# A change to a kernel

A Trainium2 kernel in raw Bass. Each change is traced through the code before it is run; then its result is given, and at the end why.

## The inputs

The reference program's inputs, by name, type and shape:

~~~text
x: float32 [64, 32, 256]
itok_B_1_198: int32 [64]
itok_B_0_7: int32 [64]
itok_B_0_6: int32 [64]
itok_B_0_15: int32 [64]
L0_cond_weights: float32 [200, 32, 32]
L0_attn_Wq: float32 [2048, 256]
L0_attn_Wk: float32 [2048, 256]
L0_attn_Wv: float32 [2048, 256]
L0_attn_Wg: float32 [2048, 256]
L0_attn_Wo: float32 [256, 2048]
L0_attn_Ws1: float32 [16, 256]
L0_attn_Ws2: float32 [1024, 16]
L0_attn_bs2: float32 [1024]
L0_attn_g_norm_weight: float32 [128]
L0_cond2_Wg: float32 [256, 1024]
L0_cond2_Wu: float32 [256, 1024]
L0_cond2_Wd: float32 [1024, 256]
L0_cond2_Ag: float32 [8, 256, 16]
L0_cond2_Bg: float32 [8, 16, 1024]
L0_cond2_Au: float32 [8, 256, 16]
L0_cond2_Bu: float32 [8, 16, 1024]
L0_cond2_Ad: float32 [8, 1024, 16]
L0_cond2_Bd: float32 [8, 16, 256]
L0_ffn_w1: float32 [682, 256]
L0_ffn_w3: float32 [682, 256]
L0_ffn_w2: float32 [256, 682]
L1_cond_W: float32 [256, 256]
L1_cond_A: float32 [8, 16, 256]
L1_cond_Bm: float32 [8, 256, 16]
L1_cond_scalings: float32 [8]
L1_attn_W_qkv: float32 [256, 768]
L1_attn_b_qkv: float32 [768]
L1_attn_W_dense: float32 [256, 256]
L1_attn_b_dense: float32 [256]
L1_cond2_W: float32 [16, 256, 256]
L1_cond2_b: float32 [16, 256]
L1_ffn_w_gate_up: float32 [1408, 256]
L1_ffn_w_down: float32 [256, 704]
~~~

## The kernel

This version passes the check below. Parts that the changes do not touch are left out, as marked.

~~~python
from contextlib import ExitStack
import concourse.bass as bass
from concourse import mybir
from concourse.bass import ds
F32 = mybir.dt.float32
F32R = mybir.dt.float32r
BF16 = mybir.dt.bfloat16
I32 = mybir.dt.int32
ALU = mybir.AluOpType
ACT = mybir.ActivationFunctionType
AX = mybir.AxisListType
P = 128
B, T, D = 64, 32, 256
BPG = P // T
# ... lines 15 to 17 left out
HQ = 4
NQ = H0 // HQ
QW = HQ * DK
SW = HQ * M0
RS = 16
RQ = 32
RW = 3 * RQ
STEPS = NQ * G
SLICE = KD * 4 * QW // G
RING = 2
PARTS = 4
LEAD = G + 1
CLAMP = 32.0
RMS_EPS = 1e-5
def attention0(nc, k, xres, x, cond, wcond, w_slices, wo, ws1, ws2b, ucol, gnorm, rope_cos, rope_sin, maskA, mask01):
    with ExitStack() as ctx:
        sb, psum, sem = k.tools(ctx)
        ident = k.ident
        TW = T * T
        WIDE = KD * 4 * QW
        PART = WIDE // PARTS
        QUAD = 4
        TOK = QUAD * P
        LAST = STEPS - 1
        hs_hi = sb("hs_hi", [P, KD, G * P], F32R)
        hs_lo = sb("hs_lo", [P, KD, G * P], F32R)
        uT = sb("uT", [RW, G * P], F32R)
        w_raw = sb("w_raw", [P, RING, SLICE])
        w_hi = sb("w_hi", [P, 2, WIDE], F32R)
        w_lo = sb("w_lo", [P, 2, WIDE], F32R)
        w_o = sb("w_o", [P, 2, HQ, D])
        w_s1 = sb("w_s1", [P, KD, RW])
        s1_hi = sb("s1_hi", [P, KD, RW], F32R)
# ... lines 51 to 58 stand in the diff
        u_col = sb("u_col", [RW, 1])
        turned = sb("turned", [P, 2, 2, 2, 2, TOK])
        flat = turned[:, :, :, :, :, :].rearrange("p b n a s t -> p (b n a s t)")
        bd = flat[:, 0:G * P].rearrange("p (g r) -> p g r", g=G)
        w_raw0 = [flat[:, 8 * TOK + j * PART:8 * TOK + (j + 1) * PART] for j in range(PARTS)]
        t1c, t1s, t2c, t2s = [sb(n, [P, TOK]) for n in ("t1c", "t1s", "t2c", "t2s")]
        v_s = sb("v_s", [P, 2, QW])
# ... lines 66 to 71 stand in the diff
        ok = sb("ok", [P, SW])
        ex = sb("ex", [P, SW])
        exz = sb("exz", [P, SW])
        mn = sb("mn", [P, HQ])
        sm = sb("sm", [P, HQ])
        sme = sb("sme", [P, HQ])
        pT_s = sb("pT_s", [P, SW])
        sq = sb("sq", [P, QW])
        ms = sb("ms", [P, HQ])
        mse = sb("mse", [P, HQ])
        mhalf = sb("mhalf", [P, HQ])
        rstd = sb("rstd", [P, HQ])
        og = sb("og", [P, QW])
        ogT_s = sb("ogT_s", [P, QW])
        PJ = [psum(f"PJ{i}", [P, QW]) for i in range(2)]
        TA = psum("TA", [P, QW])
        TB = psum("TB", [P, QW])
        AW = psum("AW", [P, QW])
        SC = psum("SC", [P, QW])
        OE = psum("OE", [P, QW])
        OO = psum("OO", [P, QW])
        chosen = v_s[0:B, :, :].rearrange("p s n -> p (s n)")
        s2_raw = [t2c[0:RW, :], t2s[0:RW, :]]
        products = [(t1c, t1s, t2c, t2s), (masked, og, sq, ogT_s)]
        scratch = nc.dram_tensor("chosen_rows", (B, TW), F32, kind="Internal").ap()
        def heads(ap, n=HQ):
            return ap.rearrange("p (h d) -> p h d", h=n)
        def pairs(ap):
            return ap.rearrange("p (a e d) -> p a e d", a=HQ // 2, e=2)
        def evens(bank):
            return bank[:, 0:2 * P].rearrange("p (a d) -> p a d", a=2)
        def twice(mask):
            return mask[:, :].unsqueeze(1).to_broadcast([P, 2, P])
        def turn_of(j):
            q = j // QUAD
            kind, pair = j % QUAD // 2, j % 2
            return q, q // QUAD % 2, kind, pair, slice(q % QUAD * TOK, (q % QUAD + 1) * TOK)
        def banks_of(j):
            return (PJ[0], PJ[1]) if j >= QUAD or j % 2 == 0 else (TA, TB)
        def products_of(j):
            return products[0 if j >= QUAD else j % 2]
        WO_AT = 4 + RING
        TURNS = QUAD * (STEPS // QUAD)
        ld = sem("ld")
        x_in = sem("x_in")
        idx_in, row_in, row_out, bd_zero, bd_in, wo_in = [sem(n) for n in "idx_in row_in row_out bd_zero bd_in wo_in".split()]
        u_high, s2_in, s2_first, s2_second = [sem(n) for n in "u_high s2_in s2_first s2_second".split()]
        w0_second, x_more = sem("w0_second"), sem("x_more")
        s1_in, s1_first, s1_second = [sem(n) for n in "s1_in s1_first s1_second".split()]
        hsT_mm, hs_first, hs_second = sem("hsT_mm"), sem("hs_first"), sem("hs_second")
        uT_mm = sem("uT_mm")
        uT_ev = sem("uT_ev")
        consts = sem("consts")
        wo_scaled = sem("wo_scaled")
        w0_in = [sem(f"w0_in{j}") for j in range(PARTS)]
        w_next = [sem("w_next_even"), sem("w_next_odd")]
        w_first, w_second = sem("w_first"), sem("w_second")
        x1_mm, x2_mm, v_mm, g_mm = sem("x1_mm"), sem("x2_mm"), sem("v_mm"), sem("g_mm")
        x1_cos, x1_sin, x2_cos, x2_sin, qk_add = [sem(n) for n in "x1_cos x1_sin x2_cos x2_sin qk_add".split()]
        s_mm, cum_mm = sem("s_mm"), sem("cum_mm")
        esT_tr, pT_tr, ogT_tr = [sem(n) for n in ("esT_tr", "pT_tr", "ogT_tr")]
# ... lines 133 to 138 stand in the diff
        w2_mm, w2_mask = sem("w2_mm"), sem("w2_mask")
        o_mm, o_sq, o_ms, o_eps, o_rstd, o_gate, o_norm = [
            sem(n) for n in ("o_mm", "o_sq", "o_ms", "o_eps", "o_rstd", "o_gate", "o_norm")]
        g_tanh, g_silu = sem("g_tanh"), sem("g_silu")
        y_mm, y_add = sem("y_mm"), sem("y_add")
        block = ctx.enter_context(nc.Block())
        LOADS = 6
        @block.sync
        def _(sp):
            sp.dma_start(idx_i[:, :], cond.unsqueeze(1)).then_inc(idx_in, 16)
            xg = x.rearrange("(g p) d -> p g d", p=P)
            sp.dma_start(w_s1[:, :, :], ws1).then_inc(s1_in, 16)
            for h in range(2):
                sp.dma_start(s2_raw[h], ws2b[:, h * QW:(h + 1) * QW]).then_inc(s2_in, 16)
            sp.dma_start(xres[:, 0:G // 2, :], xg[:, 0:G // 2, :]).then_inc(x_in, 16)
            sp.dma_start(xres[:, G // 2:G, :], xg[:, G // 2:G, :]).then_inc(x_more, 16)
            sp.wait_ge(row_in, 16)
            sp.dma_start(scratch, chosen).then_inc(row_out, 16)
            sp.wait_ge(row_out, 16)
            sp.wait_ge(bd_zero, 1)
            for b in range(BPG):
                blk = slice(b * T, (b + 1) * T)
                sp.dma_start(bd[blk, :, blk], scratch.rearrange("(g b) (a c) -> b a g c", b=BPG, a=T)[b]).then_inc(bd_in, 16)
            sp.dma_start(u_col[:, :], ucol).then_inc(ld, 16)
            for to, of in ((cosb, rope_cos), (sinb, rope_sin), (mA, maskA), (m01, mask01), (gn_col, gnorm)):
                sp.dma_start(to[:, :], of).then_inc(ld, 16)
            sp.dma_start(w_raw[:, G % RING, :], w_slices[G, :, :]).then_inc(w_next[G % RING], 16)
            sp.dma_start(w_o[:, :, :, :].rearrange("p s h d -> p (s h) d"), wo[:, 0:2 * HQ, :]).then_inc(wo_in, 16)
            for n in range(LEAD, STEPS):
                m = (n - WO_AT) // G
                if n % G == WO_AT % G and 2 <= m < NQ:
# ... lines 170 to 174 left out
        @block.gpsimd
        def _(pool):
            pool.memset(bd, 0.0).then_inc(bd_zero, 1)
            pool.wait_ge(idx_in, 16)
            pool.indirect_dma_start(chosen, None, wcond.rearrange("w a c -> w (a c)"),
                                    bass.IndirectOffsetOnAxis(ap=idx_i[:, 0:1], axis=0)).then_inc(row_in, 16)
            pool.memset(mhalf[:, :], -0.5).then_inc(consts, 1)
            pool.wait_ge(consts, 1)
            def split(n):
                slot, cols = n // G % 2, slice(n % G * SLICE, (n % G + 1) * SLICE)
                pool.wait_ge(w_first, n - G + PARTS + 1)
                pool.tensor_tensor(w_lo[:, slot, cols], w_raw[:, n % RING, :], w_hi[:, slot, cols].bitcast(F32),
                                   ALU.subtract).then_inc(w_second, 1)
            def rotate(j):
                q, _, kind, pair, _ = turn_of(j)
                to = turned[:, q % 2, kind, pair, :, :]
                if q >= 2:
                    pool.wait_ge(a_mm, QUAD * (q - 1))
                pool.wait_ge(x2_sin, j + 1)
                x1c, x1s, x2c, x2s = products_of(j)
                pool.tensor_tensor(to[:, 0, :], x1c[:, :], x2s[:, :], ALU.subtract)
                pool.tensor_tensor(to[:, 1, :], x2c[:, :], x1s[:, :], ALU.add).then_inc(qk_add, 1)
            def norm(i):
                pool.wait_ge(o_eps, i + 1)
                pool.tensor_tensor(rstd[:, :], mse[:, :], mhalf[:, :], ALU.pow).then_inc(o_rstd, 1)
                pool.wait_ge(o_rstd, i + 1)
                pool.wait_ge(o_gate, i + 1)
                pool.tensor_tensor(heads(og[:, :]), heads(og[:, :]),
                                   rstd[:, :].unsqueeze(2).to_broadcast([P, HQ, DK]), ALU.mult).then_inc(o_norm, 1)
            for j in range(PARTS // 2, PARTS):
                cols = slice(j * PART, (j + 1) * PART)
                pool.wait_ge(w_first, j + 1)
                m = pool.tensor_tensor(w_lo[:, 0, cols], w_raw0[j], w_hi[:, 0, cols].bitcast(F32), ALU.subtract)
            m.then_inc(w_second, 1)
            for j in range(QUAD):
                rotate(j)
            split(G)
            pool.wait_ge(ld, 16 * LOADS)
            pool.wait_ge(wo_in, 16)
# ... lines 214 to 219 stand in the diff
                if i >= 1:
                    norm(i - 1)
# ... lines 222 to 227 stand in the diff
                    split(LEAD + i)
                m = i // G + 1
                if i % G == 12 and 2 <= m < NQ:
                    pool.wait_ge(wo_in, 16 * m)
                    scale_out(m)
            norm(LAST)
        @block.tensor
        def _(pe):
            banks = (PJ[0], PJ[1], TA, TB, AW, SC, OE, OO)
            pe.wait_ge(x_in, 16)
            pe.wait_ge(bd_in, 16 * BPG)
            for g in range(G):
                if g == G // 2:
                    pe.wait_ge(x_more, 16)
                for c in range(KD):
                    m = pe.matmul(banks[g // 2][:, (g % 2 * KD + c) * P:(g % 2 * KD + c + 1) * P],
                                  xres[:, g, c * P:(c + 1) * P], bd[:, g, :], start=True, stop=True)
                if g % 2:
                    m.then_inc(hsT_mm, 1)
            def low_rank():
                pe.wait_ge(s1_second, 1)
                terms = [(c, w, h) for c in range(KD) for w, h in ((s1_hi, hs_hi), (s1_hi, hs_lo), (s1_lo, hs_hi))]
                for n, bank in enumerate((AW, SC, OE, OO)):
                    pe.wait_ge(hs_second, n + 5)
                    for j, (c, w, h) in enumerate(terms):
                        m = pe.matmul(bank[0:RW, :], w[:, c, :], h[:, c, n * 512:(n + 1) * 512],
                                      start=(j == 0), stop=(j == len(terms) - 1))
                    m.then_inc(uT_mm, 1)
            def quarter(j, half, done, part=slice(0, None)):
                _, slot, kind, pair, toks = turn_of(j)
                terms = [(c, w, h) for c in range(KD) for w, h in ((w_hi, hs_hi), (w_hi, hs_lo), (w_lo, hs_hi))]
                for n, (c, w, h) in list(enumerate(terms))[part]:
                    a = (kind * KD + c) * QW + (pair * 2 + half) * P
                    m = pe.matmul(banks_of(j)[half][:, :], w[:, slot, a:a + P], h[:, c, toks],
# ... lines 262 to 264 left out
            def project(i, kind, bank, done, part=slice(0, None)):
                slot, toks = i // G % 2, slice(i % G * P, (i % G + 1) * P)
                terms = [(c, h, w) for c in range(KD) for h, w in ((hs_hi, w_hi), (hs_lo, w_hi), (hs_hi, w_lo))]
                for n, (c, h, w) in list(enumerate(terms))[part]:
                    a = (kind * KD + c) * QW
                    m = pe.matmul(bank[:, :], h[:, c, toks], w[:, slot, a:a + QW], start=(n == 0), stop=(n == len(terms) - 1))
                if part.stop is None:
                    m.then_inc(done, 1)
            def x1(i):
                j = QUAD + i
                if j < TURNS:
                    pe.wait_ge(v_ev, i + 1)
                    if j >= G:
                        pe.wait_ge(w_second, j // G * G + 1 - G // 2)
                    quarter(j, 0, x1_mm)
            def x2(i, part):
                j = QUAD + i
                if j < TURNS:
                    if part.start == 0:
                        pe.wait_ge(g_silu, i + 1)
                    quarter(j, 1, x2_mm, part)
            def proj_v(i, part):
                if part.start == 0:
                    pe.wait_ge(x1_sin, min(QUAD + i, TURNS))
                    pe.wait_ge(v_ev, i)
                    pe.wait_ge(w_second, i // G * G + 1)
                project(i, 2, PJ[0], v_mm, part)
            def proj_g(i, part):
                if part.start == 0:
                    pe.wait_ge(x2_sin, min(QUAD + i, TURNS))
                    pe.wait_ge(g_silu, i)
                project(i, 3, PJ[1], g_mm, part)
            def slots(i):
                pe.wait_ge(z_rec, i * 2)
                n = i // G
# ... lines 300 to 307 stand in the diff
                m.then_inc(done, 1)
            def turn_es(i):
                pe.wait_ge(s_exp, i + 1)
                pe.wait_ge(ogT_ev, i - 1) if i >= 2 else None
                pe.wait_ge(qk_add, QUAD) if i == 0 else None
                turn(TB, es, SW // P, esT_tr)
            def scores(i):
                q, toks = i // QUAD, slice(i % QUAD * P, (i % QUAD + 1) * P)
                pe.wait_ge(qk_add, QUAD * (q + 1))
                pe.wait_ge(w2_mask, i)
                for a in range(2):
                    for s in range(2):
                        for e in range(2):
                            rows = slice(e * M0, (e + 1) * M0)
                            m = pe.matmul([AW, TA][e][:, a * P:(a + 1) * P], turned[rows, q % 2, 1, a, s, toks],
                                          turned[rows, q % 2, 0, a, s, toks], start=(s == 0), stop=(s == 1))
                m.then_inc(a_mm, 1)
            def slot_scores(i):
                pe.wait_ge(a_mask, i + 1)
                pe.wait_ge(ok_z, i)
                for h in range(HQ):
                    for b in range(BPG):
                        toks = slice(b * T, (b + 1) * T)
                        m = pe.matmul(OE[toks, h * M0:(h + 1) * M0], masked[toks, h * P + b * T:h * P + (b + 1) * T],
                                      es[toks, h * M0:(h + 1) * M0], start=True, stop=True, tile_position=(b * T, b * T))
                m.then_inc(ok_mm, 1)
            def turn_og(i):
                pe.wait_ge(esT_ev, min(i + 2, STEPS))
                pe.wait_ge(o_norm, i + 1)
                turn(TB, og, HQ, ogT_tr)
            def heads_out(i):
                pe.wait_ge(ogT_ev, i + 1)
# ... lines 340 to 345 left out
            def turn_p(i):
                pe.wait_ge(p_z, i + 1)
                turn(TA, exz, SW // P, pT_tr)
            def slot_weights(i):
                pe.wait_ge(pT_ev, i + 1)
                pe.wait_ge(esT_ev, i + 1)
                pe.wait_ge(y_add, i - 1) if i >= 2 else None
                for h in range(HQ):
                    rows, col = slice(h % 2 * M0, (h % 2 + 1) * M0), slice(h // 2 * P, (h // 2 + 1) * P)
                    m = pe.matmul([AW, TA][h % 2][:, col], esT_s[rows, col], pT_s[rows, col], start=True, stop=True)
                m.then_inc(w2_mm, 1)
            def values(i):
                pe.wait_ge(w2_mask, i + 1)
                pe.wait_ge(v_ev, i + 1)
                pe.wait_ge(o_gate, i)
                pe.wait_ge(o_sq, i)
                for h in range(HQ):
                    m = pe.matmul(OO[:, h * P:(h + 1) * P], masked[:, h * P:(h + 1) * P], v_s[:, i % 2, h * P:(h + 1) * P],
                                  start=True, stop=True)
                m.then_inc(o_mm, 1)
            A = slice(0, None)
            pe.wait_ge(w0_second, PARTS // 2)
            pe.wait_ge(hs_second, 4)
            for j in range(2):
                quarter(j, 0, x1_mm)
                quarter(j, 1, x2_mm)
            low_rank()
            for j in range(2, QUAD):
                pe.wait_ge(x1_sin, j - 1)
                quarter(j, 0, x1_mm)
                pe.wait_ge(x2_sin, j - 1)
                quarter(j, 1, x2_mm)
            pe.wait_ge(uT_ev, 4)
            pe.wait_ge(s2_second, 2)
            slots(0)
# ... lines 381 to 386 stand in the diff
                more = i < LAST
                if i >= 1:
                    values(i - 1)
                scores(i)
                x1(i)
                if more:
                    slots(i + 1)
                slot_scores(i)
                if i >= 2:
# ... lines 396 to 406 stand in the diff
                    turn_es(i + 1)
                    proj_g(i + 1, A)
            values(LAST)
            heads_out(LAST - 1)
            turn_og(LAST)
            heads_out(LAST)
        @block.scalar
        def _(act):
            def copy(out_, in_, ready, n, done):
                act.wait_ge(ready, n)
                act.activation(out_, in_, ACT.Copy).then_inc(done, 1)
            def v_out(i):
# ... lines 419 to 425 stand in the diff
            def g_t(i):
                act.wait_ge(g_mm, i + 1)
                act.wait_ge(o_gate, i - 1) if i >= 2 else None
                act.activation(gs[:, i % 2, :], PJ[1][:, :], ACT.Tanh, scale=0.5).then_inc(g_tanh, 1)
            def split(n):
                slot, cols = n // G % 2, slice(n % G * SLICE, (n % G + 1) * SLICE)
                act.wait_ge(w_next[n % RING], 16 * ((n - G) // RING + 1))
                act.activation(w_hi[:, slot, cols], w_raw[:, n % RING, :], ACT.Copy).then_inc(w_first, 1)
            for j in range(PARTS):
                part = slice(j * G // PARTS, (j + 1) * G // PARTS)
                act.dma_start(w_raw0[j].rearrange("p (g n) -> p g n", n=SLICE),
                              w_slices[part, :, :].rearrange("g p n -> p g n")).then_inc(w0_in[j], 16)
            act.wait_ge(s1_in, 16)
            act.activation(s1_hi[:, :, :], w_s1[:, :, :], ACT.Copy).then_inc(s1_first, 1)
            act.wait_ge(s2_in, 32)
            for h in range(2):
                act.activation(w_s2[:, h * QW:(h + 1) * QW], s2_raw[h], ACT.Copy).then_inc(s2_first, 1)
            def w_high(j):
                act.wait_ge(w0_in[j], 16)
                act.activation(w_hi[:, 0, j * PART:(j + 1) * PART], w_raw0[j], ACT.Copy).then_inc(w_first, 1)
            w_high(0)
            w_high(1)
            for n, bank in enumerate((PJ[0], PJ[1], TA, TB, AW, SC, OE, OO)):
                act.wait_ge(hsT_mm, n + 1)
                act.activation(hs_hi[:, :, 2 * n * P:(2 * n + 2) * P].rearrange("p c (g r) -> p g c r", g=2),
                               bank[:, :].rearrange("p (g c r) -> p g c r", g=2, c=KD), ACT.Copy).then_inc(hs_first, 1)
            w_high(2)
            w_high(3)
            act.wait_ge(ld, 16 * LOADS)
# ... lines 455 to 460 stand in the diff
            esT_out(0)
            split(G)
            def square(i):
                act.wait_ge(o_mm, i + 1)
                act.wait_ge(o_ms, i)
                act.activation(sq[:, :], OO[:, :], ACT.Square).then_inc(o_sq, 1)
            def ogT_out(i):
                act.wait_ge(y_mm, i)
                copy(ogT_s[:, :], TB[:, :], ogT_tr, i + 1, ogT_ev)
            for i in range(STEPS):
                more = i < LAST
                if i >= 1:
                    square(i - 1)
                if LEAD + i < STEPS:
                    split(LEAD + i)
                act.wait_ge(ok_min, i + 1)
                act.wait_ge(p_z, i)
                act.wait_ge(p_sum, i)
                for h in range(HQ):
                    cols = slice(h * M0, (h + 1) * M0)
                    act.activation(ex[:, cols], ok[:, cols], ACT.Exp, scale=-1.0, bias=mn[:, h:h + 1]).then_inc(ok_exp, 1)
                if more:
                    s_e(i + 1)
                act.wait_ge(w2_mm, i)
                copy(pT_s[:, :], TA[:, 0:SW], pT_tr, i + 1, pT_ev)
                if i >= 1:
                    ogT_out(i - 1)
                if more:
                    v_out(i + 1)
                    esT_out(i + 1)
                    g_t(i + 1)
            square(LAST)
            ogT_out(LAST)
        @block.vector
        def _(dve):
            dve.wait_ge(s1_first, 1)
            dve.tensor_tensor(s1_lo[:, :, :], w_s1[:, :, :], s1_hi[:, :, :].bitcast(F32), ALU.subtract).then_inc(s1_second, 1)
            low = slice(2 * RQ, RW)
            dve.wait_ge(s2_first, 2)
            for h in range(2):
                cols = slice(h * QW, (h + 1) * QW)
                dve.tensor_tensor(w_s2[low, cols], s2_raw[h][low, :], w_s2[low, cols].bitcast(F32), ALU.subtract).then_inc(s2_second, 1)
            for j in range(PARTS // 2):
                cols = slice(j * PART, (j + 1) * PART)
                dve.wait_ge(w_first, j + 1)
                dve.tensor_tensor(w_lo[:, 0, cols], w_raw0[j], w_hi[:, 0, cols].bitcast(F32), ALU.subtract).then_inc(w0_second, 1)
            for n, bank in enumerate((PJ[0], PJ[1], TA, TB, AW, SC, OE, OO)):
                dve.wait_ge(hs_first, n + 1)
                cols = slice(2 * n * P, (2 * n + 2) * P)
                dve.tensor_tensor(hs_lo[:, :, cols].rearrange("p c (g r) -> p g c r", g=2),
                                  bank[:, :].rearrange("p (g c r) -> p g c r", g=2, c=KD),
                                  hs_hi[:, :, cols].bitcast(F32).rearrange("p c (g r) -> p g c r", g=2),
# ... lines 513 to 531 stand in the diff
                dve.wait_ge(p_z, i)
                cols = slice(half * SW // 2, (half + 1) * SW // 2)
                dve.reciprocal(enz[:, cols], SC[:, SW:2 * SW][:, cols]).then_inc(z_rec, 1)
            def silu(i):
                dve.wait_ge(g_tanh, i + 1)
                dve.scalar_tensor_tensor(out=gs[:, i % 2, :], in0=gs[:, i % 2, :], scalar=1.0, in1=PJ[1][:, :],
                                         op0=ALU.add, op1=ALU.mult).then_inc(g_silu, 1)
            def y_out(i):
                dve.wait_ge(y_mm, i + 1)
                dve.tensor_tensor(xres[:, i % G, :], AW[:, 2 * P:2 * P + D], xres[:, i % G, :], ALU.add).then_inc(y_add, 1)
            def gated(i):
                dve.wait_ge(g_silu, i + 1)
                dve.wait_ge(o_sq, i + 1)
                dve.wait_ge(ogT_tr, i)
                dve.tensor_tensor(og[:, :], OO[:, :], gs[:, i % 2, :], ALU.mult).then_inc(o_gate, 1)
            def u_low(n):
                dve.wait_ge(u_high, n + 1)
                rows, cols = slice(RQ, RQ + RS), slice(n * 512, (n + 1) * 512)
                dve.tensor_tensor(uT[rows, cols], (AW, SC, OE, OO)[n][rows, :], uT[rows, cols].bitcast(F32),
                                  ALU.subtract).then_inc(uT_ev, 1)
            def norm_sum(i):
                dve.wait_ge(o_sq, i + 1)
                dve.tensor_reduce(ms[:, :], heads(sq[:, :]), AX.X, ALU.add).then_inc(o_ms, 1)
                dve.wait_ge(o_ms, i + 1)
                dve.wait_ge(p_eps, i + 1)
                dve.wait_ge(o_rstd, i)
                dve.scalar_tensor_tensor(out=mse[:, :], in0=ms[:, :], scalar=1.0 / DK, in1=sme[:, :],
                                         op0=ALU.mult, op1=ALU.add).then_inc(o_eps, 1)
            for j in range(QUAD):
                x1_by_cos(j)
                x1_by_sin(j)
                x2_by_both(j)
# ... lines 564 to 569 left out
            for i in range(STEPS):
                j, more = QUAD + i, i < LAST
# ... lines 572 to 584 left out
                dve.scalar_tensor_tensor(out=ok[:, :], in0=OE[:, 0:SW], scalar=-1.0, in1=enz[:, :],
# ... lines 586 to 588 left out
                if more:
# ... lines 590 to 602 left out
                if more:
# ... lines 604 to 606 left out
                for odd, bank in enumerate((AW, TA)):
                    m = dve.tensor_tensor(pairs(masked[:, :])[:, :, odd, :], evens(bank), twice(m01), ALU.mult)
                m.then_inc(w2_mask, 1)
            y_out(LAST - 1)
            gated(LAST)
            norm_sum(LAST)
            y_out(LAST)
def mlp0(nc, k, xres, raw, following, idx, wg, wu, wd, ag, au, ad, bg, bu, bd, w1, w3, w2):
# ... lines 615 to 625 left out
    with ExitStack() as ctx:
        sb, psum, sem = k.tools(ctx)
# ... lines 628 to 649 left out
        bank = [psum(f"m{i}", [P, W]) for i in range(8)]
# ... lines 651 to 676 left out
        def low(eng, n, done):
            eng.wait_ge(w_first, n + 1)
            for r, _, hi, lo in parts_of(n):
                m = eng.tensor_tensor(lo, r, hi.bitcast(F32), ALU.subtract)
            m.then_inc(done, 1)
        def high(act, n):
            act.wait_ge(w_in[n], 16 * len(pieces[n]))
            for r, _, hi, _ in parts_of(n):
                m = act.activation(hi, r, ACT.Copy)
# ... lines 686 to 704 left out
        def h_low(eng, n, m, s, first, second):
            eng.wait_ge(first, n)
            eng.tensor_tensor(hT[1][s, m % 2, :], h[s, m % 2, :], hT[0][s, m % 2, :].bitcast(F32),
                              ALU.subtract).then_inc(second, 1)
        @block.gpsimd
        def _(pool):
            pool.memset(ones[:, :], 1.0).then_inc(ones_set, 1)
            pool.memset(sums[:, :], 0.0).then_inc(ones_set, 1)
            def u_low(i):
                pool.wait_ge(u_first, i + 1)
                pool.tensor_tensor(ug_p[1][:, :], ugm[:, :], ug_p[0][:, :].bitcast(F32), ALU.subtract)
                pool.tensor_tensor(uu_p[1][:, :], uum[:, :], uu_p[0][:, :].bitcast(F32), ALU.subtract).then_inc(u_second, 1)
# ... lines 717 to 731 left out
        def _(pe):
            def product(out_, w, x, cols, start, stop):
                for j, (a, b) in enumerate(((0, 0), (1, 0), (0, 1))):
                    q = pe.matmul(out_, w[a][cols], x[b], start=start and j == 0, stop=stop and j == 2)
# ... lines 736 to 845 left out
        def _(act):
            def xT_out(i):
                act.wait_ge(xT_tr, i + 1)
                for c in range(KD):
                    m = act.activation(xT[0][:, c, :], bank[c][:, :], ACT.Copy)
                m.then_inc(xT_first, 1)
            def u_high(i):
                act.wait_ge(u_mask, i + 1)
                act.activation(ug_p[0][:, :], ugm[:, :], ACT.Copy)
                act.activation(uu_p[0][:, :], uum[:, :], ACT.Copy).then_inc(u_first, 1)
            def h_high(n, m, s, ready, first, used, start=None):
# ... lines 857 to 861 left out
                act.activation(hT[0][s, m % 2, :], h[s, m % 2, :], ACT.Copy).then_inc(first, 1)
            def step(i, nxt=True):
# ... lines 864 to 872 left out
                act.activation(adm_p[0][:, :], adm[:, :], ACT.Copy).then_inc(ad_first, 1)
# ... lines 874 to 876 left out
                for c in range(KD):
                    m = act.activation(zT[0][:, c, :], bank[4 + c][:, :], ACT.Copy, scale=0.5)
# ... lines 879 to 896 left out
        def _(dve):
            def spread(i):
                return hot[:, ds(i * BS, BS)].unsqueeze(2).to_broadcast([P, BS, T])
# ... lines 900 to 903 left out
            def xT_low(i):
                dve.wait_ge(xT_first, i + 1)
                for c in range(KD):
                    m = dve.tensor_tensor(xT[1][:, c, :], bank[c][:, :], xT[0][:, c, :].bitcast(F32), ALU.subtract)
# ... lines 908 to 929 left out
            def ternary(to, w, col, p=P):
# ... lines 931 to 933 left out
                return dve.tensor_tensor(to, to.bitcast(F32), w, ALU.subtract)
# ... lines 935 to 958 left out
            def step(i, nxt=True, far=True):
# ... lines 960 to 976 left out
                dve.tensor_tensor(adm_p[1][:, :], adm[:, :], adm_p[0][:, :].bitcast(F32), ALU.subtract).then_inc(ad_second, 1)
# ... lines 978 to 980 left out
                for c in range(KD):
                    m = dve.scalar_tensor_tensor(out=zT[1][:, c, :], in0=bank[4 + c][:, :], scalar=0.5,
                                                 in1=zT[0][:, c, :].bitcast(F32), op0=ALU.mult, op1=ALU.subtract)
# ... lines 984 to 1029 left out
def attention1(nc, k, xres, here, last):
    idx_i, wc_s, aa_s, bm_s, scal_s, wqkv_s, bqkv_s, wden_s, bden_s, cneg_s, rcos_s, rsin_s = here
    HD, NH = 16, 16
    with ExitStack() as ctx:
        sb, psum, sem = k.tools(ctx)
# ... lines 1035 to 1049 left out
        (following_in, b_add, idx_cast, hot_set, x_copy, xT_tr, xT_ev, a_mm, a_mask, c_mm, cT_ev, qk_mm, v_mm, qk_add,
         v_add, r_cos, r_sin, r_sum, qT_tr, kT_tr, qT_ev, kT_ev, s_mm, s_cut, s_max, s_sub, s_exp, s_sum, s_rec, e_tr,
         o_mm, o_nrm, oT_tr, oT_ev, y_mm, y_add, pads) = [sem("a1_" + n) for n in (
            "following_in b_add idx_cast hot_set x_copy xT_tr xT_ev a_mm a_mask c_mm cT_ev qk_mm v_mm qk_add "
            "v_add r_cos r_sin r_sum qT_tr kT_tr qT_ev kT_ev s_mm s_cut s_max s_sub s_exp s_sum s_rec e_tr "
# ... lines 1055 to 1075 left out
        def _(pool):
            pool.memset(qk[:, :, :], 0.0).then_inc(pads, 1)
            def front(g):
# ... lines 1079 to 1081 left out
                cos = rcos_s[:, :].unsqueeze(1).to_broadcast([P, 2 * NH, 4])
                sin = rsin_s[:, :].rearrange("p (s d) -> p s d", s=2).unsqueeze(1).to_broadcast([P, 2 * NH, 2, 2])
# ... lines 1084 to 1101 left out
            pool.tensor_copy(last.hot_t[:, :, :], last.hot[:, :].unsqueeze(2).to_broadcast([last.BR, B, T])).then_inc(e_hot, 1)
# ... lines 1103 to 1105 left out
            pool.tensor_tensor(last.be_s[low, :], last.be_raw[low, :], last.be_s[low, :].bitcast(F32), ALU.subtract).then_inc(e_bias, 1)
# ... lines 1107 to 1220 left out
        def _(act):
            def x_out(g):
                act.activation(x_st[:, :], xres[:, ds(g, 1), :].rearrange("p a d -> p (a d)"), ACT.Copy).then_inc(x_copy, 1)
            def xT_out(g):
                act.wait_ge(xT_tr, g + 1)
                act.activation(xT[:, :, :].rearrange("p c r -> p (c r)"), A[:, 0:D], ACT.Copy).then_inc(xT_ev, 1)
            def c_out(g):
                act.wait_ge(c_mm, g + 1)
                act.activation(cT[:, :, :].rearrange("p c r -> p (c r)"), A[:, 0:D], ACT.Copy).then_inc(cT_ev, 1)
            def qk_out(g):
                for t_, bank, tr, ev in ((qT, QK, qT_tr, qT_ev), (kT, KT, kT_tr, kT_ev)):
                    act.wait_ge(tr, g + 1)
                    act.wait_ge(s_mm, g)
                    act.activation(t_[:, :, :].rearrange("p c r -> p (c r)"), bank[:, :], ACT.Copy).then_inc(ev, 1)
            def soft(g):
                act.wait_ge(s_sub, g + 1)
                act.activation(ex[:, :, :], sh[:, :, :], ACT.Exp, scale=HD ** -0.5).then_inc(s_exp, 1)
            def oT_out(g):
                act.wait_ge(oT_tr, g + 1)
                act.activation(oT[:, :, :].rearrange("p c r -> p (c r)"), O[:, 0:D], ACT.Copy).then_inc(oT_ev, 1)
# ... lines 1241 to 1266 left out
        def _(dve):
# ... lines 1268 to 1274 left out
            def choose(g):
                dve.wait_ge(a_mm, g + 1)
                dve.tensor_tensor(am_[:, :].rearrange("p (b t) -> p b t", t=T), A[:, 0:P].rearrange("p (b t) -> p b t", t=T),
                                  hot[:, ds(g * BPG, BPG)].unsqueeze(2).to_broadcast([P, BPG, T]), ALU.mult).then_inc(a_mask, 1)
# ... lines 1279 to 1284 left out
            def cut(g):
                dve.wait_ge(s_mm, g + 1)
                dve.tensor_tensor(s[:, :, :].rearrange("p (r a) j -> p r a j", r=4),
                                  S[:, :, 0:4 * T].rearrange("p r (a j) -> p r a j", a=4),
                                  cneg_s[:, :].unsqueeze(1).unsqueeze(1).to_broadcast([P, 4, 4, T]), ALU.add).then_inc(s_cut, 1)
            def soft(g):
# ... lines 1291 to 1293 left out
                dve.tensor_tensor(sh[:, :, :], s[:, :, :], mx[:, :].unsqueeze(2).to_broadcast([P, NH, T]),
                                  ALU.subtract).then_inc(s_sub, 1)
            def turn_e(g):
                dve.wait_ge(s_exp, g + 1)
# ... lines 1298 to 1302 left out
            def o_out(g):
                dve.wait_ge(o_mm, g + 1)
                dve.wait_ge(s_rec, g + 1)
                dve.tensor_tensor(heads(o[:, :]), heads(O[:, 0:D]), rs[:, :].unsqueeze(2).to_broadcast([P, NH, HD]),
# ... lines 1307 to 1377 left out
def mlp1(nc, k, xres, out, last):
# ... lines 1379 to 1383 left out
    with ExitStack() as ctx:
        sb, psum, sem = k.tools(ctx)
# ... lines 1386 to 1546 left out
        def _(act):
            def xT_out(g):
# ... lines 1549 to 1551 left out
                act.activation(xT[:, g % 2, :, :].rearrange("p c r -> p (c r)"), XY[:, 0:D], ACT.Copy).then_inc(xT_ev, 1)
            def yT_out(g):
                act.wait_ge(y_tr, g + 1)
                act.activation(yqT[:, g % 2, :, :].rearrange("p c r -> p (c r)"), XY[:, D:2 * D], ACT.Copy,
# ... lines 1556 to 1561 left out
            def hT_out(g):
                act.wait_ge(h_tr, g + 1)
                act.activation(hqT[:, g % 2, :, :].rearrange("p c r -> p (c r)"), HT[:, 0:HC * P], ACT.Copy,
                               bias=-RND).then_inc(hT_ev, 1)
            def w1_high(c):
                for n, (a, b) in enumerate(BANKS):
                    act.wait_ge(w_tr, c * NB + n + 1)
                    for x, y, f in parts(a, b):
                        m = act.activation(w1_hi[:, c, x:y], turned(c, x, y), ACT.Copy, scale=f)
# ... lines 1571 to 1578 left out
            act.activation(w2qT[:, 0:HC - 1, 0:P], GU[:, 0:(HC - 1) * P].rearrange("p (m c) -> p m c", c=P), ACT.Copy, bias=-RND)
            act.activation(w2qT[0:hw[-1], HC - 1, 0:P], GU[0:hw[-1], (HC - 1) * P:HC * P], ACT.Copy, bias=-RND).then_inc(w2_first, 1)
# ... lines 1581 to 1591 left out
        def _(dve):
            def w1_low(c):
                for n, (a, b) in enumerate(BANKS):
                    dve.wait_ge(w_hi, c * NB + n + 1)
                    for x, y, f in parts(a, b):
                        m = dve.scalar_tensor_tensor(out=w1_lo[:, c, x:y], in0=turned(c, x, y), scalar=f,
                                                     in1=w1_hi[:, c, x:y].bitcast(F32), op0=ALU.mult, op1=ALU.subtract)
# ... lines 1599 to 1666 left out
            def sb(name, shape, dt=F32):
                return ctx.enter_context(nc.sbuf_tensor(name, shape, dt))
            def psum(name, shape, dt=F32):
                return ctx.enter_context(nc.psum_tensor(name, shape, dt))
            def sem(name):
                made.append(nc.alloc_semaphore(name=name))
                return made[-1]
# ... lines 1674 to 1680 left out
        sb, _, sem = tools(whole)
# ... lines 1682 to 1706 left out
def layout(i):
    import numpy as np
# ... lines 1709 to 1712 left out
    by_half = np.arange(QW).reshape(HQ // 2, 2, 2, DK // 2).transpose(0, 2, 1, 3).ravel()
    w = np.stack([rows(i["L0_attn_W" + c].T).reshape(P, KD, NQ, QW)[..., by_half if c in "qk" else slice(None)] for c in "qkvg"], 3)
    slices = w.transpose(2, 0, 3, 1, 4).reshape(NQ, P, G, SLICE).transpose(0, 2, 1, 3).reshape(STEPS, P, SLICE)
    s1, s2 = np.zeros((D, RW), np.float32), np.zeros((RW, H0 * M0), np.float32)
# ... lines 1717 to 1719 left out
        if n != 1:
            s2[n * RQ + RS] = i["L0_attn_bs2"]
    NH1 = 16
    by_part = np.arange(3 * D).reshape(NH1, 3, D // NH1).transpose(1, 0, 2).ravel()
    return {
        "x": i["x"].reshape(B * T, D), "cond": i["itok_B_1_198"], "wcond": i["L0_cond_weights"],
        "w_slices": slices,
        "wo": rows(i["L0_attn_Wo"].T), "ws1": rows(s1),
        "ws2b": s2,
        "gnorm": i["L0_attn_g_norm_weight"].reshape(DK, 1),
        "ada0": i["itok_B_0_7"],
        "wg": rows(i["L0_cond2_Wg"]), "wu": rows(i["L0_cond2_Wu"]), "wd": rows(i["L0_cond2_Wd"]),
        "ag": ranks(i["L0_cond2_Ag"]), "au": ranks(i["L0_cond2_Au"]), "ad": ranks(i["L0_cond2_Ad"]),
        "bg": i["L0_cond2_Bg"].reshape(P, -1), "bu": i["L0_cond2_Bu"].reshape(P, -1), "bd": i["L0_cond2_Bd"].reshape(P, -1),
        "w1": rows(i["L0_ffn_w1"].T), "w3": rows(i["L0_ffn_w3"].T), "w2": i["L0_ffn_w2"].T,
        "ada1": i["itok_B_0_6"],
        "wc": rows(i["L1_cond_W"].T), "aa": rows(i["L1_cond_A"].reshape(P, D).T),
        "bm": i["L1_cond_Bm"].transpose(0, 2, 1).reshape(P, D), "scal": np.repeat(i["L1_cond_scalings"], 16).reshape(P, 1),
        "wqkv1": rows(i["L1_attn_W_qkv"][:, by_part]), "bqkv1": i["L1_attn_b_qkv"][by_part],
        "wden": rows(i["L1_attn_W_dense"]), "bden": i["L1_attn_b_dense"],
        "expert": i["itok_B_0_15"],
        "we": i["L1_cond2_W"].reshape(-1, KD, P, D).transpose(0, 2, 1, 3), "be": np.concatenate([i["L1_cond2_b"]] * 3),
        "w1i": i["L1_ffn_w_gate_up"], "w2i": i["L1_ffn_w_down"],
    }
def constants():
    import numpy as np
    def rotary(width):
        inv = 1.0 / np.float32(10000.0) ** (np.arange(0, width, 2, dtype=np.float32) / width)
        angle = np.arange(T, dtype=np.float32)[:, None] * inv[None].astype(np.float32)
        c, s = np.cos(angle), np.sin(angle)
        return np.tile(np.concatenate([c, c], 1), (BPG, 1)), np.tile(np.concatenate([-s, s], 1), (BPG, 1))
# ... lines 1751 to 1757 stand in the diff
        "identity": np.eye(P, dtype=np.float32), "ucol": (np.arange(RW) % (2 * RQ) == RS).astype(np.float32).reshape(RW, 1),
        "slot": np.where(np.arange(3 * 16) // 16 == 1, -1, np.arange(3 * 16) % 16).astype(np.float32).reshape(3 * 16, 1),
        "pcol": (np.arange(P) // 16).astype(np.float32).reshape(P, 1), "prow": np.arange(P, dtype=np.float32).reshape(P, 1),
        "rope_cos": np.cos(turn0), "rope_sin": np.sin(turn0),
        "mask_scale": seen * np.float32(DK ** -0.5), "mask01": seen,
        "cneg": np.tile(later, (BPG, 1)), "rcos1": cos1, "rsin1": sin1,
    }
def kernel(**inputs):
    import numpy as np
    import concourse.bacc as bacc
    from concourse.bass_utils import run_bass_kernel_spmd
    nc = bacc.Bacc("TRN2", target_bir_lowering=False, num_devices=1)
    arrays, aps = {}, {}
    for name, a in {**layout({n: np.asarray(v) for n, v in inputs.items()}), **constants()}.items():
        a = np.ascontiguousarray(a)
        arrays[f"in_{name}"] = a
        aps[name] = nc.dram_tensor(f"in_{name}", a.shape, mybir.dt.from_np(a.dtype), kind="ExternalInput").ap()
    out = nc.dram_tensor("out_rows", (B * T, D), F32, kind="ExternalOutput").ap()
    build(nc, aps, out)
    r = run_bass_kernel_spmd(nc, [arrays], core_ids=[0])
    return r.results[0]["out_rows"].reshape(B, T, D)
~~~

## The check

Each version is built for the chip and then run in the instruction-level simulator with its race detector on. The run must end, and the outputs must be finite and agree with the reference within bounds. A version can fail by a data race, a semaphore race, a deadlock, NaN or inf, wrong values, a read of memory that it has not written, or a refusal by the build. The simulator fills memory that was never written with NaN and refuses most reads of bytes that still belong to an earlier tile.

## Change 1, to the kernel above

~~~diff
--- before.py
+++ after.py
@@ -51,8 +51,8 @@
         s1_lo = sb("s1_lo", [P, KD, RW], F32R)
         w_s2 = sb("w_s2", [RW, H0 * M0], F32R)
         gn_col = sb("gn_col", [P, 1])
-        cosb = sb("cosb", [P, TOK])
-        sinb = sb("sinb", [P, TOK])
+        cosb = sb("cosb", [P, T])
+        sinb = sb("sinb", [P, T])
         mA = sb("mA", [P, P])
         m01 = sb("m01", [P, P])
         idx_i = sb("idx_i", [B, 1], I32)
@@ -66,6 +66,9 @@
         gs = sb("gs", [P, 2, QW])
         sclip = sb("sclip", [P, SW])
         es = sb("es", [P, SW])
+        m01_r = sb("m01_r", [P, P], F32R)
+        es_hi = sb("es_hi", [P, SW], F32R)
+        es_lo = sb("es_lo", [P, SW], F32R)
         enz = sb("enz", [P, SW])
         esT_s = sb("esT_s", [P, SW])
         masked = sb("masked", [P, QW])
@@ -133,6 +136,7 @@
         esT_ev, pT_ev, ogT_ev = [sem(n) for n in ("esT_ev", "pT_ev", "ogT_ev")]
         v_ev = sem("v_ev")
         s_clip, s_exp, z_rec = sem("s_clip"), sem("s_exp"), sem("z_rec")
+        s_first, s_second, m01_in = sem("s_first"), sem("s_second"), sem("m01_in")
         a_mm, a_mask = sem("a_mm"), sem("a_mask")
         ok_mm, ok_z, ok_min, ok_exp = [sem(n) for n in ("ok_mm", "ok_z", "ok_min", "ok_exp")]
         p_sum, p_eps, p_z = sem("p_sum"), sem("p_eps"), sem("p_z")
@@ -214,6 +218,11 @@
             def scale_out(m):
                 w = w_o[:, m % 2, :, :]
                 pool.tensor_scalar(w, w, gn_col[:, 0:1], 0.5, ALU.mult, ALU.mult).then_inc(wo_scaled, 1)
+            def slots_low(i):
+                pool.wait_ge(s_first, i + 1)
+                pool.wait_ge(cum_mm, i)
+                pool.tensor_tensor(es_lo[:, :], es[:, :], es_hi[:, :].bitcast(F32), ALU.subtract).then_inc(s_second, 1)
+            slots_low(0)
             scale_out(0)
             scale_out(1)
             for i in range(STEPS):
@@ -222,6 +231,8 @@
                 pool.wait_ge(ok_exp, HQ * (i + 1))
                 pool.wait_ge(pT_tr, i)
                 pool.tensor_tensor(exz[:, :], ex[:, :], enz[:, :], ALU.mult).then_inc(p_z, 1)
+                if i < LAST:
+                    slots_low(i + 1)
                 if QUAD + i < TURNS:
                     rotate(QUAD + i)
                 if LEAD + i < STEPS:
@@ -300,8 +311,9 @@
                 pe.matmul(SC[:, 0:SW], uT[:, i % G * P:(i % G + 1) * P], w_s2[:, n * SW:(n + 1) * SW],
                           start=True, stop=True).then_inc(s_mm, 1)
             def running(i):
-                pe.wait_ge(s_exp, i + 1)
-                pe.matmul(SC[:, SW:2 * SW], m01[:, :], es[:, :], start=True, stop=True).then_inc(cum_mm, 1)
+                pe.wait_ge(s_second, i + 1)
+                pe.matmul(SC[:, SW:2 * SW], m01_r[:, :], es_hi[:, :], start=True, stop=False)
+                pe.matmul(SC[:, SW:2 * SW], m01_r[:, :], es_lo[:, :], start=False, stop=True).then_inc(cum_mm, 1)
             def turn(bank, src, n, done):
                 for h in range(n):
                     m = pe.transpose(bank[:, h * P:(h + 1) * P], src[:, h * P:(h + 1) * P], ident[:, :])
@@ -381,6 +393,7 @@
             proj_v(0, A)
             proj_g(0, A)
             pe.wait_ge(ld, 16 * LOADS)
+            pe.wait_ge(m01_in, 1)
             running(0)
             turn_es(0)
             for i in range(STEPS):
@@ -396,11 +409,10 @@
                     heads_out(i - 2)
                 x2(i, A)
                 turn_p(i)
-                if more:
-                    running(i + 1)
                 if i >= 1:
                     turn_og(i - 1)
                 if more:
+                    running(i + 1)
                     proj_v(i + 1, A)
                 slot_weights(i)
                 if more:
@@ -419,7 +431,10 @@
                 copy(v_s[:, i % 2, :], PJ[0][:, :], v_mm, i + 1, v_ev)
             def s_e(i):
                 act.wait_ge(s_clip, i + 1)
+                act.wait_ge(s_second, i)
                 act.activation(es[:, :], sclip[:, :], ACT.Exp).then_inc(s_exp, 1)
+                act.wait_ge(cum_mm, i)
+                act.activation(es_hi[:, :], sclip[:, :], ACT.Exp).then_inc(s_first, 1)
             def esT_out(i):
                 act.wait_ge(w2_mm, i)
                 copy(esT_s[:, :], TB[:, 0:SW], esT_tr, i + 1, esT_ev)
@@ -455,6 +470,7 @@
             for n, bank in enumerate((AW, SC, OE, OO)):
                 act.wait_ge(uT_mm, n + 1)
                 act.activation(uT[:, n * 512:(n + 1) * 512], bank[0:RW, :], ACT.Identity, bias=u_col[:, 0:1]).then_inc(u_high, 1)
+            act.activation(m01_r[:, :], m01[:, :], ACT.Copy).then_inc(m01_in, 1)
             s_e(0)
             v_out(0)
             g_t(0)
@@ -513,19 +529,23 @@
                                   ALU.subtract).then_inc(hs_second, 1)
             dve.wait_ge(ld, 16 * LOADS)
             dve.wait_ge(s2_second, 2)
+            def turned_by(out_, bank, table):
+                by = "p (b t) -> p b t"
+                return dve.tensor_tensor(out_.rearrange(by, t=T), bank[:, :].rearrange(by, t=T),
+                                         table[:, :].unsqueeze(1).to_broadcast([P, TOK // T, T]), ALU.mult)
             def x1_by_cos(j):
                 dve.wait_ge(x1_mm, j + 1)
                 dve.wait_ge(qk_add, j if j >= QUAD else max(j - 1, 0))
-                dve.tensor_tensor(products_of(j)[0][:, :], banks_of(j)[0][:, :], cosb[:, :], ALU.mult).then_inc(x1_cos, 1)
+                turned_by(products_of(j)[0][:, :], banks_of(j)[0], cosb).then_inc(x1_cos, 1)
             def x1_by_sin(j):
-                dve.tensor_tensor(products_of(j)[1][:, :], banks_of(j)[0][:, :], sinb[:, :], ALU.mult).then_inc(x1_sin, 1)
+                turned_by(products_of(j)[1][:, :], banks_of(j)[0], sinb).then_inc(x1_sin, 1)
             def x2_by_both(j):
                 dve.wait_ge(x2_mm, j + 1)
-                dve.tensor_tensor(products_of(j)[2][:, :], banks_of(j)[1][:, :], cosb[:, :], ALU.mult).then_inc(x2_cos, 1)
-                dve.tensor_tensor(products_of(j)[3][:, :], banks_of(j)[1][:, :], sinb[:, :], ALU.mult).then_inc(x2_sin, 1)
+                turned_by(products_of(j)[2][:, :], banks_of(j)[1], cosb).then_inc(x2_cos, 1)
+                turned_by(products_of(j)[3][:, :], banks_of(j)[1], sinb).then_inc(x2_sin, 1)
             def clip(i):
                 dve.wait_ge(s_mm, i + 1)
-                dve.wait_ge(s_exp, i)
+                dve.wait_ge(s_first, i)
                 dve.tensor_scalar(sclip[:, :], SC[:, 0:SW], CLAMP, -CLAMP, ALU.min, ALU.max).then_inc(s_clip, 1)
             def z(i, half):
                 dve.wait_ge(cum_mm, i + 1)
@@ -1751,7 +1771,7 @@
     j, t = np.arange(P)[:, None], np.arange(P)[None]
     seen = ((j // T == t // T) & (j <= t)).astype(np.float32)
     inv0 = 1.0 / np.float32(10000.0) ** (np.arange(0, DK, 2, dtype=np.float32) / DK)
-    turn0 = np.tile((np.arange(T, dtype=np.float32)[:, None] * inv0[None].astype(np.float32)).T, (2, QW // T))
+    turn0 = np.tile((np.arange(T, dtype=np.float32)[:, None] * inv0[None].astype(np.float32)).T, (2, 1))
     cos1, sin1 = rotary(4)
     later = np.where(np.arange(T)[None] > np.arange(T)[:, None], np.float32(-1e30), np.float32(0))
     return {
~~~

### Trace

1. The hunks in order.
- `cosb`, `sinb` shrink from [P, TOK] to [P, T], so 512 columns become 32.
- New SBUF tiles: `m01_r` [P, P], `es_hi` [P, SW], `es_lo` [P, SW], all F32R.
- New semaphores: `s_first`, `s_second`, `m01_in`.
- Pool: `slots_low(0)` before `scale_out(0)`, and `slots_low(i + 1)` after the `exz` product.
- PE: `running` waits `s_second` and issues two matmuls into `SC[:, SW:2 * SW]`. There is one wait on `m01_in` before `running(0)`. `running(i + 1)` moves behind `turn_og(i - 1)`.
- ACT: `s_e` gains a wait on `s_second`, a wait on `cum_mm` and a second Exp into `es_hi`. A copy fills `m01_r`.
- DVE: `turned_by` broadcasts the [P, T] table, and `clip` waits `s_first`.
- Host: `turn0` is tiled (2, 1) instead of (2, QW // T).

2. Shapes and space. The heads give DK = P = 128, since `heads_out` and `gn_col` [P, 1] use `DK` as partitions and `ogT_s` is [P, QW]. QW = 4·128 = 512 and TOK = 4·128 = 512. M0 = 64, because `rows = slice(e * M0, (e + 1) * M0)` covers 128 partitions for e in 0, 1. SW = 256. The tables free 2·480·4 = 3840 bytes per partition. The new tiles take 512 + 1024 + 1024 = 2560 bytes. The net change is −1280 bytes, so space closes.

3. Does the host table match? `np.arange(T)[:, None] * inv0[None]` is [32, 64], since `inv0` has 64 entries. Its transpose is [64, 32], and tiling (2, 1) gives [128, 32], which is [P, T]. The old form tiled columns 16 times to 512, so column c held time c mod 32. In `turned_by`, `bank[:, :]` [P, 512] is viewed as [P, 16, 32] with t innermost, and the table becomes [P, 1, 32] broadcast to [P, 16, 32]. Element (b, t) reads `table[:, t]`, the same value as before. The DMA loads `cosb[:, :]` from [128, 32], and the shapes agree.

4. Is `turned_by` legal? Its inputs are one PSUM operand and one SBUF operand with a step-0 middle dimension, and the output is SBUF. One PSUM tensor input is allowed. The outputs `products_of(j)` are t1c and the like, or `masked`, `og`, `sq`, `ogT_s`, all [P, 512]. Slices with `[:, :]` rearrange cleanly. The function returns the instruction and `.then_inc` is attached. The order of increments is unchanged.

5. `m01_r`. Who writes it, and is it ready? ACT runs `act.wait_ge(ld, 16 * LOADS)` before the uT loop. LOADS = 6 counts `ucol` and five tables, including `(m01, mask01)`. The copy follows and increments `m01_in`, for which PE waits before `running(0)`. m01 holds 0 and 1, which are exact under rounding.

6. The arithmetic. `es_hi` is an F32R output of Exp, rounded on write. `es_lo` = es − es_hi, rounded to F32R. `es` and `es_hi` both come from Exp of the same `sclip`, so es_hi is the rounded es. The sum of the two products restores near-fp32 precision. A matmul with both operands F32R matches the pattern of `quarter`, so the dtypes pair. K = 128 and the moving operand has 256 columns. The output is 256 fp32 columns in half of bank SC, which holds 512.

7. The accumulate flags in SC. `slots(i+1)` writes `SC[:, 0:SW]` with start=True, and `running` issues start=True then start=False into the other half. Can a `slots` land between the two? Both sit on PE in program order and the two `running` matmuls are adjacent. Nothing intervenes, so the second one accumulates onto the first.

8. Bank collisions on SC. `running(i+1)` writes SC while DVE may read it. DVE reads SC in `clip` and in `z`. What keeps `clip(i+1)` apart from `running(i+1)`? `running` waits `s_second ≥ i+2`. That comes from Pool after `s_first ≥ i+2`, which comes from ACT after `s_clip ≥ i+2`. So `clip(i+1)` is complete. The `z(i)` halves read SC's upper half. `slots(i+1)` waits `z_rec ≥ 2(i+1)`, and `clip(i+1)` follows `s_mm ≥ i+2`. So `z(i)` is complete too. The next `slots(i+2)` waits `z_rec ≥ 2(i+2)`, which follows `cum_mm ≥ i+2`. The bank stays single-user.

9. `es` hazards. Writer: ACT `s_e(i)`. Readers: `turn_es(i-1)` on PE and, newly, Pool `slots_low(i-1)`, plus `slot_scores(i-1)`, which reads `es`. The old version had `running(i-1)` as a reader. `s_e(i+1)` is issued in iteration i after `ok_min ≥ i+1`. That semaphore follows `ok_mm ≥ i+1`, the completion of `slot_scores(i)`. In PE order `turn_es(i)` and `running(i)` come before `slot_scores(i)`, and PE completes in order, so those reads are covered. Pool's read of `es` for i is covered by `act.wait_ge(s_second, i)` inside `s_e(i)`: at index i+1 it waits for i+1 increments, the last being `slots_low(i)`.

10. `es_hi` and `es_lo` hazards. ACT writes `es_hi` for index i after `cum_mm ≥ i`, so `running(i-1)` has finished, and its Pool reader finished by the `s_second ≥ i` wait. Pool writes `es_lo` for i after `cum_mm ≥ i`. Pool reads `es` after `s_first ≥ i+1` only. Is the first Exp, carrying `s_exp`, known complete by then? Both are ACT instructions and `s_first` belongs to the later one. The Trainium skill calls the ACT queue strict FIFO, and the older code relies on the same form, for instance `act.activation(ug_p[0]...)` without an increment followed by one with `u_first`. ACT completes in order, so `s_first` implies `s_exp`'s instruction too.

11. `sclip` hazards. `clip(i)` rewrites it after `s_first ≥ i`, which covers both Exps of index i−1, the second being the later. The wait moved from `s_exp` to the later event, as the new reader requires.

12. Deadlock, first trip. PE runs `slots(0)`, `proj_v(0)` and `proj_g(0)`, then waits `m01_in` and `s_second ≥ 1`. ACT: uT copies, `m01_r`, `s_e(0)` with zero waits, then `v_out(0)`. DVE performs `clip(0)` on `s_mm`. Pool reaches `slots_low(0)` after `rotate(0..3)`, `split(G)`, `ld` and `wo_in`. `split(G)` needs `w_first ≥ PARTS + 1 = 5`. On ACT, `split(G)` comes after `esT_out(0)`. `esT_out(0)` waits `esT_tr ≥ 1`, from PE `turn_es(0)`, which sits behind `running(0)`. `running(0)` waits `s_second ≥ 1` from Pool.

13. Does that close a ring? Pool `split(G)`: `pool.wait_ge(w_first, n - G + PARTS + 1)` with n = G gives 5. ACT increments of `w_first` before `esT_out(0)`: `w_high(0..3)`, four. The fifth is ACT `split(G)`, printed after `esT_out(0)`: 
```
            esT_out(0)
            split(G)
```
Pool program order is `for j in range(QUAD): rotate(j)`, `split(G)`, waits, `scale_out` definition, `slots_low(0)`. So Pool waits for ACT `split(G)`. ACT is inside `esT_out(0)`, waiting for `esT_tr`. PE is in `running(0)`, waiting for `s_second ≥ 1`, which Pool gives only after `split(G)`.

14. Is any link escapable? `running(0)` precedes `turn_es(0)` in the printed PE code, and `turn_es` is the only place that uses `esT_tr`. ACT `copy` inside `esT_out` waits `esT_tr, i + 1` = 1. `w_first` is incremented only by `w_high` and ACT `split` in the printed `attention0`. The hunk around `act.activation(m01_r...)` shows `s_e(0)`, `v_out(0)`, `g_t(0)`, and the printed kernel has then `esT_out(0)` and `split(G)`, with no split between. Before the change `running(0)` waited only for `s_exp ≥ 1` from ACT, so Pool was not in this chain. The ring is Pool → ACT → PE → Pool and holds on every schedule.

15. Later trips, briefly. In iteration i, Pool's `slots_low(i + 1)` follows `p_z`, and ACT's `s_e(i + 1)` follows its `ok_exp`, so no further ring shows there. PE `turn_p(i)` precedes `running(i + 1)`, and `running` needs `s_second`, supplied after `exz`. Those trips are never reached.

16. Weighing. The tables, accumulate flags, bank use and buffer reuse all close. The startup ring does not: Pool `split(G)` wants `w_first` 5, ACT wants `esT_tr` 1, PE wants `s_second` 1. No race was found to precede it. The forecast is that the run stops before step 0 of the attention loop, with the engines waiting on each other.

Verdict before the run: it deadlocks (chance of passing: 4 in 100).

### Result

The version deadlocked.

~~~text
DeadlockException: Deadlock detected!
simulate(): machine quiescent with 13 timeline(s) still parked — deadlock:
  Core 0: PL waits for ACT, ACT waits for PE, PE waits for PL.
  The program has branches, so an instruction said to be still to come may never run.
  Core 0: PL is stuck at I-216 (TensorTensor, kernel.py:190): w_first (Sem131) is 4 and must be >= 5. ACT I-7766 (Activation, kernel.py:448) would add 1, but comes 1 instruction after I-7764, where ACT is stuck; 47 more instructions would add to it.
  Core 0: ACT is stuck at I-7764 (Activation, kernel.py:429): esT_tr (Sem144) is 0 and must be >= 1. PE I-1408 (Matmult, kernel.py:319) would add 1, but comes 4 instructions after I-1403, where PE is stuck; 63 more instructions would add to it.
  Core 0: PE is stuck at I-1403 (Matmult, kernel.py:315): s_second (Sem155) is 0 and must be >= 1. PL I-221 (TensorTensor, kernel.p
~~~

## Trying a fix

Step 13 found this ring. I-216 is Pool's `split(G)`, with `w_first` 4 of 5; I-7764 is ACT's copy in `esT_out(0)`, `esT_tr` 0 of 1; I-1403 is PE's `running(0)`, `s_second` 0 of 1. The message is cut inside Pool's I-221. Issuing ACT's split first breaks it.

~~~diff
--- before.py
+++ after.py
@@ -475,6 +475,6 @@
             v_out(0)
             g_t(0)
+            split(G)
             esT_out(0)
-            split(G)
             def square(i):
                 act.wait_ge(o_mm, i + 1)
~~~

ACT's `split(G)` needs only the `w_next` load, so `w_first` reaches 5 before ACT waits on `esT_tr`. Pool then reaches `slots_low(0)`, whose `s_first` ACT has already raised, and `running(0)` and `turn_es(0)` follow. No count or space total changes, and slot 1 of `w_hi` has no earlier reader. The remaining risk is a fault the startup stop hid: a later trip through left-out DVE lines, or a race. Chance of passing: 85 in 100.

The patched version passed the check.

The run confirms that the swap cures the ring and that no second fault shows in the simulator; the patched version was not run on a chip. All of the change is kept. ACT now runs `esT_out(0)` only after the `w_next` load of slice G has landed. `slots_low(0)` still stands behind Pool's `ld` and `wo_in` waits, so `running(0)` now needs the `w_o` load too; no printed wait makes that a ring.

## Why change 1 failed

The rule comes from the code: each engine runs its stream in order, and a wait never passes when every increment that it still lacks lies, through a ring of waits, behind that wait. Before the change `running(0)` waited only for `s_exp`, an ACT increment issued before `esT_out(0)`. PE's printed waits for Pool up to `turn_es(0)`, such as `proj_v(0)`'s for `w_second` and `turn_es(0)`'s for `qk_add`, were for increments that Pool issues ahead of `split(G)`. A chip would hang on the same semaphores (not run).

The trace in hindsight. The forecast was right, and by the reported cause. Steps 12 to 14 decided it.

Step 12, "`s_e(0)` with zero waits", is false: `act.wait_ge(s_clip, i + 1)` demands 1; only the `s_second` and `cum_mm` waits are for 0. Step 14, "`turn_es` is the only place that uses `esT_tr`", is false: `esT_out` waits on it. `turn_es` is its only printed incrementer. Step 14's "so Pool was not in this chain" is also too strong: `turn_es(0)` already waited for Pool's `qk_add` 4, but those increments come ahead of `split(G)`.

Step 9's link from `ok_min` to `ok_mm`, step 12's `clip(0)` call and step 8's single-user bank rest partly on left-out DVE lines. Step 10's in-order completion on ACT goes further than the cited strict FIFO. Step 2's appeal to `heads_out` rests on left-out PE lines.

To carry over. When a change makes another engine supply a semaphore, list every wait ahead of that supplier in its own stream, and follow each one back to see whether it needs the consumer's later work.
